# A change to a kernel

A Trainium2 kernel in raw Bass. Each change is traced through the code before it is run; then its result is given, and at the end why.

## The inputs

The reference program's inputs, by name, type and shape:

~~~text
x: float32 [128, 64, 128]
ctx_1024: float32 [128, 64, 128]
mask_BxS2_ff1: float32 [128, 64]
mask_BxS2_bk0: bool [128, 64]
g_xattn: float32 [4]
g_ffn: float32 [4]
L0_xattn_Wq: float32 [1024, 128]
L0_xattn_Wk: float32 [256, 128]
L0_xattn_Wv: float32 [256, 128]
L0_xattn_Wo: float32 [128, 1024]
L0_ffn_W_qkv: float32 [128, 384]
L0_ffn_b_qkv: float32 [384]
L0_ffn_W_gate: float32 [128, 8]
L0_ffn_b_gate: float32 [8]
L0_ffn_W_experts: float32 [8, 128, 128]
L0_ffn_b_experts: float32 [8, 128]
L1_xattn_Wq: float32 [128, 128]
L1_xattn_bq: float32 [128]
L1_xattn_Wk: float32 [128, 128]
L1_xattn_bk: float32 [128]
L1_xattn_Wv: float32 [128, 128]
L1_xattn_bv: float32 [128]
L1_xattn_Wo: float32 [128, 128]
L1_xattn_bo: float32 [128]
L1_ffn_sg: float32 [352, 128]
L1_ffn_su: float32 [352, 128]
L1_ffn_sd: float32 [128, 352]
L1_ffn_rg: float32 [7, 352, 128]
L1_ffn_ru: float32 [7, 352, 128]
L1_ffn_rd: float32 [7, 128, 352]
L1_ffn_wr: float32 [7, 128]
L1_ffn_rb: float32 [7]
L2_xattn_rms_scale: float32 [128]
L2_xattn_q_w: float32 [4, 128, 32]
L2_xattn_kv_w: float32 [2, 1, 128, 32]
L2_xattn_out_w: float32 [4, 32, 128]
L2_ffn_Wr: float32 [128, 8]
L2_ffn_br: float32 [8]
L2_ffn_W1: float32 [8, 128, 512]
L2_ffn_W2: float32 [8, 512, 128]
L3_xattn_Wq: float32 [128, 1024]
L3_xattn_Wk: float32 [128, 1024]
L3_xattn_Wv: float32 [128, 1024]
L3_xattn_Wo: float32 [1024, 128]
L3_ffn_W_r: float32 [128, 128]
L3_ffn_W_k: float32 [128, 128]
L3_ffn_W_v: float32 [128, 128]
L3_ffn_mu_r: float32 [128]
L3_ffn_mu_k: float32 [128]
~~~

## The kernel

This version passes the check below. Parts that the changes do not touch are left out, as marked.

~~~python
import itertools
from contextlib import ExitStack
import concourse.bass as bass
from concourse import mybir
ALU = mybir.AluOpType
ACT = mybir.ActivationFunctionType
F32 = mybir.dt.float32
F32R = mybir.dt.float32r
U8 = mybir.dt.uint8
U32 = mybir.dt.uint32
BF16 = mybir.dt.bfloat16
AX_X = mybir.AxisListType.X
P = 128
B, S, D = 128, 64, 128
NT = B * S // P
GT = 256
TPG = GT // P
BPG = GT // S
NG = B * S // GT
PAIRS = NG // 2
LN_EPS = 1e-5
RMS_EPS = 1e-6
F32_MIN = -3.4028234663852886e38
E_F32 = 2.718281828459045
MASK_FILL = -2.3819763e38
I_FF, E_FF1 = 352, 7
FFN2, E_FF2 = 512, 8
E_FF0 = 8
ROPE_D = 32
CREDIT = 64
SMALL = [
    ("gates", 8), ("ident", 128),
    ("l0x_wq", 1024), ("l0x_wk", 256), ("l0x_wv", 256), ("l0x_wo", 1024),
    ("l0f_wq", 128), ("l0f_wk", 128), ("l0f_wv", 128), ("l0f_bq", 1), ("l0f_bk", 1), ("l0f_bv", 64),
    ("l0f_wg", 8), ("l0f_bg", 8), ("l0f_we", 1024), ("l0f_be", 128),
    ("l1x_wq", 128), ("l1x_wk", 128), ("l1x_wv", 128), ("l1x_bq", 1), ("l1x_bk", 1), ("l1x_bv", 128),
    ("l1x_wo", 128), ("l1x_bo", 128),
    ("l1f_wg", 7), ("l1f_bg", 7), ("l1f_shared", 2 * 352 + 3 * 128),
    ("l2x_scale", 1), ("l2x_wq", 256), ("l2x_wk", 256), ("l2x_wv", 32), ("l2x_wo", 128),
    ("l2f_wg", 8), ("l2f_bg", 8),
    ("l3f_wr", 128), ("l3f_wk", 128), ("l3f_wv", 128), ("l3f_mur", 1), ("l3f_muk", 1),
    ("earlier", 64), ("rope", 256),
]
SMALL_AT, _n = {}, 0
for _name, _w in SMALL:
    SMALL_AT[_name] = (_n, _n + _w)
    _n += _w
SMALL_W = _n
LATE_AT = SMALL_AT["l0x_wq"][0]
FIRST_W = SMALL_AT["l0x_wo"][1]
LATE = ["l3x_wq", "l3x_wk", "l3x_wv", "l3x_wo"]
for _i, _name in enumerate(LATE):
    SMALL_AT[_name] = (LATE_AT + 1024 * _i, LATE_AT + 1024 * (_i + 1))
assert LATE_AT + 1024 * len(LATE) <= SMALL_AT["l1x_wq"][0]
EXPERT1 = 2 * I_FF + 3 * D
EXPERT1_UP = 4 * I_FF
EXPERT2 = FFN2 + 4 * D
HID1 = [(0, 128), (128, 128), (256, 96)]
CHUNK = 8
NCHUNK = NT // CHUNK
REGION = B * S + GT
TILES1 = 2 * B * S // GT + E_FF1 - 1
TILES2 = B * S // GT + E_FF2 - 1
ROWS1 = E_FF1 * REGION
ROWS = E_FF2 * REGION
XG = 2
XG1 = 4
WG = 3
UNIT0 = NG
POOL_HEADS = {"l0f": range(1, 16, 3), "l1x": range(1, 16, 2)}
class Layer:
    def __init__(self, n, name, order, uses, body_banks, heads=0, scale=1.0, cross=False,
                 experts=0, top=0):
        self.n, self.name, self.order, self.uses = n, name, order, uses
        self.body_banks = body_banks
        self.heads, self.scale, self.cross = heads, scale, cross
        self.experts, self.top = experts, top
# ... lines 78 to 87 stand in the diff
def stages(text):
    out = []
    for word in text.split():
        name = word.rstrip("+-")
        lag = word.count("+") - word.count("-")
        kind = name.rstrip("0123456789.")
        numbers = [int(k) for k in name[len(kind):].split(".")] if name != kind else [0]
        out.append(((kind, *numbers), lag))
    return out
def make_layers():
    attention = {"T": 2, "A": 2}
    narrow = {"T": 2, "A": 1}
    l0x = Layer(0, "l0x", stages(
        "L++ T0- F+ S0 T1- S1 A0- M++ Q0+ P0 K0+ N0 A1- Q1+ P1 Q2+ W0- N1 Q3+ W1- V0+"),
        attention, (6, 7), 16, 64 ** -0.5, True)
    l0f = Layer(1, "l0f", stages(
# ... lines 104 to 110 stand in the diff
        "L++ S0 F+ T0- Q+ P0 A0- K+ X0- M++ V+ W0-"),
        {"T": 1, "A": 1}, (6, 7), 4, 32 ** -0.5, True)
    l2f = Layer(5, "l2f", [], {}, (0, 1, 2, 3), experts=E_FF2, top=1)
    l3x = Layer(6, "l3x", stages(
        "F+ T0- S0 T1- P0 S1 Q2+ N0 Q0+ A0- K2+ Q1+ V0+ A1- P1 K0+ N1 W0- Q3+ K3+ L++ V2+ W1- M++ V3+ K1+ V1+"),
        attention, (6, 7), 16, 64 ** -0.5, True)
    l3f = Layer(7, "l3f", stages("KF L++ F+ M++ RF VF"), {}, (0, 1, 2))
    return [l0x, l0f, l1x, l1f, l2x, l2f, l3x, l3f]
class Group:
    def __init__(self, layer, pair, par):
        self.layer, self.pair, self.par = layer, pair, par
    def ahead(self, n):
        k = self.par + n
        return Group(self.layer, self.pair + k // 2, k % 2)
    def back(self, n):
        return self.ahead(-n)
    def tile(self, t):
        return self.pair * (2 * TPG) + (self.par * TPG + t)
class Step:
    def __init__(self, sem, layers, per):
        self.credit = max(CREDIT, 4 * max(per.values()))
        self.sem, self.per, self.base, n = sem, per, {}, self.credit
        for layer in layers:
            self.base[layer.n] = n
            n += per.get(layer.name, 0) * NG
        self.base[len(layers)] = n
    def after(self, g, k):
        per = self.per[g.layer.name]
        return g.pair * (2 * per) + (self.base[g.layer.n] + g.par * per + k + 1)
class DmaStep:
    def __init__(self, sems, layers, per):
        self.credit = max(CREDIT, 2 * max(per.values()))
        self.sems, self.per, self.base, n = sems, per, {}, self.credit
        for layer in layers:
            self.base[layer.n] = n
            n += per.get(layer.name, 0) * PAIRS
    def sem(self, g):
        return self.sems[g.par]
    def all(self, g):
        per = self.per[g.layer.name]
        return g.pair * per + (self.base[g.layer.n] + per)
class Ring:
    def __init__(self, slots, uses, base):
        self.slots, self.uses, self.base = slots, uses, base
        assert 2 * uses % len(slots) == 0
        self.total = NG * uses // len(slots)
    def bank(self, g, u):
        return self.slots[(g.par * self.uses + u) % len(self.slots)]
    def count(self, g, u):
        n = g.par * self.uses + u
        per_pair = 2 * self.uses // len(self.slots)
        return g.pair * per_pair + (self.base[self.slots[n % len(self.slots)]] + n // len(self.slots) + 1)
def build(nc, x_in, ctx_in, ctxT_in, mask1_in, mask2_in, small_in, late_in, w1_in, w2_in, out):
    layers = make_layers()
    L0X, L0F, L1X, L1F, L2X, L2F, L3X, L3F = layers
    base = {b: CREDIT for b in range(8)}
    bank_base = []
    for layer in layers:
        bank_base.append(dict(base))
        layer.front_ring = Ring((4,) if layer.mid else (4, 5), len(layer.front), dict(base))
        layer.body_ring = Ring(layer.body_banks, len(layer.body), dict(base))
        rings = [layer.front_ring, layer.body_ring]
        if layer.mid:
            layer.mid_ring = Ring((5,), len(layer.mid), dict(base))
            rings.append(layer.mid_ring)
        if layer.heads:
            layer.score_ring = Ring((0, 2), TPG, dict(base)) if layer is not L2X else Ring((0,), 1, dict(base))
            rings.append(layer.score_ring)
        for ring in rings:
            for b in ring.slots:
                base[b] += ring.total
    bank_base.append(dict(base))
    ctx = ExitStack()
    with ctx:
        def sb(name, shape, dt=F32):
            return ctx.enter_context(nc.sbuf_tensor(name, shape, dt))
        def step(name, **per):
            return Step(ctx.enter_context(nc.semaphore(name)), layers, per)
        def dma_step(name, **per):
            return DmaStep([ctx.enter_context(nc.semaphore(f"{name}{i}")) for i in range(2)], layers, per)
# ... lines 191 to 449 left out
        def traverse(eng, do, start, top2, top1, unrolled=()):
            for layer in layers:
# ... lines 452 to 458 left out
                def iteration(at, whole=False):
                    for item, lag in layer.order:
                        g = at.ahead(lag)
                        if whole or 0 <= g.pair < PAIRS:
                            do(layer, item, g)
                last = min(lag for _, lag in layer.order)
# ... lines 465 to 480 left out
        def _(sp):
# ... lines 482 to 525 left out
            def do(layer, item, g):
                if item == ("L", 0) and layer.cross:
# ... lines 528 to 531 left out
                    else:
                        u = len(layer.front) - 1
# ... lines 534 to 537 left out
                if item == ("QK", 0):
# ... lines 539 to 632 left out
        def _(pool):
# ... lines 634 to 733 left out
            def do(layer, item, g):
                if item == ("L", 0):
# ... lines 736 to 745 left out
                if item == ("QK", 0) and layer in (L0F, L1X):
# ... lines 747 to 764 left out
        def _(pe):
# ... lines 766 to 771 left out
            def last_uses(layer, kinds):
                return [v for v, item in enumerate(layer.front) if item[0] in kinds][-2:]
# ... lines 774 to 796 left out
            def mm3(o, weights, a, n, hi, lo):
                w_hi, w_lo = (part[:, a:a + n] for part in halves(weights))
# ... lines 799 to 801 left out
            def front(layer, item, g):
                ring = layer.mid_ring if item in layer.mid else layer.front_ring
# ... lines 804 to 809 left out
                if kind == "E":
# ... lines 811 to 817 left out
                if kind == "F":
# ... lines 819 to 826 left out
                if layer.cross and layer is not L2X and kind in ("QK", "K", "V"):
# ... lines 828 to 849 left out
                elif kind == "QK":
                    mm(o[:, 0:GT], w(layer.name + "_wq"), xT)
                    last = mm(o[:, GT:2 * GT], w(layer.name + "_wk"), cT if layer.cross else xT)
                elif kind == "V":
# ... lines 854 to 866 left out
                elif kind == "C":
# ... lines 868 to 870 left out
                elif kind == "Y":
                    wait_drained(ring, g, layer.use(("C", 0)))
# ... lines 873 to 896 left out
            def heads_turned(layer, g, u):
                ring, fr = layer.body_ring, layer.front_ring
                wait_drained(fr, g, layer.use(("V", 0)))
# ... lines 900 to 914 left out
            def do(layer, item, g):
                ring, fr = layer.body_ring, layer.front_ring
                kind = item[0]
                if kind in ("L", "M", "H", "P", "N", "D"):
                    return
                if item in layer.front or item in layer.mid:
                    front(layer, item, g)
# ... lines 922 to 924 left out
                if kind == "S":
# ... lines 926 to 928 left out
                    if t == 0:
                        for v in last_uses(layer, ("Q", "K", "QK")):
# ... lines 931 to 991 left out
                elif kind == "A":
                    t = item[1]
                    ut = layer.use(("T", t))
                    if t == 0:
                        for v in last_uses(layer, ("V",)):
# ... lines 997 to 1233 left out
        def _(act):
# ... lines 1235 to 1278 left out
            def do(layer, item, g):
                ring, fr = layer.body_ring, layer.front_ring
                kind = item[0]
                if kind == "L" and layer is L2X:
# ... lines 1283 to 1290 left out
                if kind == "M" and layer is L2X:
# ... lines 1292 to 1298 left out
                if kind in ("L", "M", "H", "N", "S", "D"):
                    return
                u = layer.use(item) if kind != "P" else None
                if kind == "F":
# ... lines 1303 to 1326 left out
                elif kind == "QK":
# ... lines 1328 to 1335 left out
                elif kind == "V" and layer in (L0X, L3X):
# ... lines 1337 to 1341 left out
                elif kind == "V" and layer is L0F:
# ... lines 1343 to 1350 left out
                elif kind == "V" and layer is L1X:
# ... lines 1352 to 1358 left out
                elif kind == "V" and layer is L2X:
# ... lines 1360 to 1369 left out
                elif kind == "C":
# ... lines 1371 to 1499 left out
        def _(dve):
# ... lines 1501 to 1726 left out
            def do(layer, item, g):
                ring, fr = layer.body_ring, layer.front_ring
                kind = item[0]
                u = layer.use(item) if kind not in ("L", "M", "H", "S", "P", "N", "D") else None
                if kind == "L":
# ... lines 1732 to 1734 left out
                elif kind == "M":
                    normalise(layer, g)
                elif kind == "F" and layer is L3F:
                    mix(g)
                elif kind == "F" and layer in split_layers:
# ... lines 1740 to 1774 left out
                elif kind == "R":
# ... lines 1776 to 1783 left out
                    wait_drained(layer.mid_ring, g, layer.use(("Y", 0)))
# ... lines 1785 to 1787 left out
                elif kind == "Y":
# ... lines 1789 to 1804 left out
                elif kind == "E":
# ... lines 1806 to 1810 left out
                    if j == 1:
                        wait_drained(layer.mid_ring, g, layer.use(("E", t, 0)))
# ... lines 1813 to 1948 left out
            def gate_pair(c):
# ... lines 1950 to 1952 left out
                order = first_e[:, 0:ne].unsqueeze(1).to_broadcast([P, CHUNK, ne])
# ... lines 1954 to 1959 left out
                for k, src in enumerate((logit, rest)):
# ... lines 1961 to 1964 left out
                    chain(dve.tensor_tensor(split(eq), split(eq), order, ALU.mult))
                    chain(dve.tensor_reduce(which, split(eq), AX_X, ALU.max))
                    chain(dve.tensor_tensor(pk, order, wide(which), ALU.is_equal))
# ... lines 1968 to 2219 left out
~~~

## The check

Each version is built for the chip and then run in the instruction-level simulator with its race detector on. The run must end, and the outputs must be finite and agree with the reference within bounds. A version can fail by a data race, a semaphore race, a deadlock, NaN or inf, wrong values, a read of memory that it has not written, or a refusal by the build. The simulator fills memory that was never written with NaN and refuses most reads of bytes that still belong to an earlier tile.

## Change 1, to the kernel above

~~~diff
--- before.py
+++ after.py
@@ -78,10 +78,10 @@
         self.front = []
         self.mid = []
         self.body = []
-        for item, lag in order:
+        for item, lag in sorted(order, key=lambda one: -max(one[1], 1)):
             if item[0] in ("L", "M", "H", "S", "P", "N", "D"):
                 continue
-            part = self.front if lag == 1 else self.mid if item[0] in ("C", "E", "Y") else self.body
+            part = self.front if lag >= 1 else self.mid if item[0] in ("C", "E", "Y") else self.body
             part.extend([item] * uses.get(item[0], 1))
     def use(self, item):
         return (self.front if item in self.front else self.mid if item in self.mid else self.body).index(item)
@@ -104,7 +104,7 @@
         "F+ S1 C G+ D1 L++ QK+ T0- E0.0 T1- P0 M++ E0.1 H+ A- E1.0 V+ P1 E1.1 R- S0+ D0+ Y"),
         {"T": 2}, (6, 7), 16, 8 ** -0.5, False, E_FF0, 2)
     l1x = Layer(2, "l1x", stages(
-        "F+ QK+ S1 L++ T0- T1- P0 A0- P1 M++ V+ S0+ X0- W0-"),
+        "S1 L++ T0- T1- P0 A0- P1 M++ V+ F++ QK++ S0+ X0- W0-"),
         narrow, (6, 7), 16, 8 ** -0.5, True)
     l1f = Layer(3, "l1f", [], {}, (0, 1, 2, 3), experts=E_FF1, top=2)
     l2x = Layer(4, "l2x", stages(
~~~

### Trace

1. The hunks alter the following.
- Hunk 1: `Layer.__init__` walks `sorted(order, key=lambda one: -max(one[1], 1))`, and `front` takes `lag >= 1`. This touches the lists that number uses of banks 4 to 7.
- Hunk 2: in `l1x`, F and QK go from lag 1 to lag 2 and move behind `V+`. `S1` becomes first. This touches the F and QK operands, the queries and the spread keys, and front banks 4 and 5.

2. Does the sort renumber other layers? The key is -1 for every lag of 1 or less and -2 for lag 2, and Python's sort is stable. In the printed orders of l0x, l0f, l2x, l3x and l3f, the lag-2 items are L and M only, which `continue` skips. Lag 1 meets both `lag == 1` and `lag >= 1`. Their lists stay identical, including l0f's `mid`.

3. The l1x lists come next. The lag-2 items sort as L, M, F, QK, followed by S1, T0, T1, P0, A0, P1, V, S0, X0, W0. `front` is F, QK, V, as before. `body` is T0 twice, T1 twice, A0, X0, W0, also as before. Without the `>=`, F and QK would have fallen into `body`. Ring uses, totals and `base` keep their values.

4. Does the issue order still match the ring numbers? `bank` gives (4,5)[(par*3+u)%2]. Even groups put F, QK, V in 4, 5, 4; odd groups use 5, 4, 5. At group g the order is V(g+1), F(g+2), QK(g+2).
- First trips: g=-2 issues F(0), QK(0), since V(-1) is filtered out. g=-1 issues V(0), F(1), QK(1).
- Middle, g=10: V(11), F(12), QK(12).
- End, with NG=32: g=29 issues V(30), F(31), QK(31); g=30 issues V(31) alone.
The stream is F, QK, V per group throughout, the same as `count` assumes: F(0) is 1 on bank 4, QK(0) 1 on bank 5, V(0) 2 on bank 4, F(1) 2 on bank 5, above the base.

5. Could a front use wait on a later one? F(g+2) reuses the bank of QK(g+1), QK(g+2) that of V(g+1), and V(g+2) that of F(g+2). Each predecessor is issued earlier. The bank-free waits close no cycle.

6. Does the prologue reach lag 2? `iteration` uses `at.ahead(lag)` with `0 <= g.pair < PAIRS`, and `L++` and `M++` already needed group 0 at at=-2. The minimum lag remains -1. The loop bounds are left out, but they already had to serve lags from -1 to 2.

7. Are the inputs of F(g+2) ready? L(g+2) and M(g+2) precede F(g+2) in the same string, so the producer comes first on every queue. Less time covers the load, which costs speed alone.

8. Does the context survive until V? The queue's L handler takes `u = len(layer.front) - 1`, which is V, index 2. L(g+3) is issued in the trip after QK(g+2), before V(g+2). With two parity slots it replaces group g+1, whose V(g+1) was issued the trip before. The slot declaration is left out; the old order also had L(g+2) issued while group g+1 awaited its QK and V, which requires at least two slots.

9. Are query and key buffers overwritten too early? Previously S0(g+1) preceded QK(g+2), and S1(g+1) followed it. Now QK(g+2) precedes both S0(g+1) and S1(g+1). S1(g) moved ahead of everything, and P1(g), its consumer, precedes QK(g+2). Parity buffers therefore lose group g only after S1(g) and P1(g) are issued, so either an explicit wait for S1(g) or an order through P1(g) stays satisfiable. With a single buffer, the evacuation of QK(g+2) would have to wait for S1(g+1), while S0(g+1) still needs the old contents. The declarations and waits (747 to 764, 1328 to 1335) are left out, so this is not proved.

10. Does S wait for its own operands? S at t=0 loops `last_uses(layer, ("Q", "K", "QK"))`, index 1. QK(g+1) is issued one trip before S0(g+1). S1 follows S0 of its group. For A, `last_uses(layer, ("V",))` is index 2; V(g+1) still precedes A0(g+1) by two trips. Neither value wait becomes circular.

11. Could counters mixing kinds shift? `Step.after` assumes a fixed order per group. S0 then S1, and F, QK, V keep theirs. A semaphore shared between QK and X0 or W0 would change order; none is printed for l1x.

12. Weighing: bank numbering, prologue and value waits all close. The riskiest access is the write of QK(g+2) operands against S(g+1) and S(g); the placement after `S1` and `P1` closes it for parity buffers. The residue is hidden buffer depth, which would surface as deadlock or a race. A pass is forecast.

Verdict before the run: it passes the check (chance of passing: 73 in 100).

### Result

The version passed the check.

## Why change 1 passed

A near version deadlocked:

~~~text
DeadlockException: Deadlock detected!
simulate(): machine quiescent with 5 timeline(s) still parked — deadlock:
  Core 0: PE waits for ACT, ACT waits for PE.
  The program has branches, so an instruction said to be still to come may never run.
  Core 0: PE is stuck at I-8419 (EventSemaphore, just before kernel.py:775): drained4 (Sem112) is 305 and must be >= 306. ACT I-28039 (Activation, kernel.py:1334) would add 1, but comes 2 instructions after I-28037, where ACT is stuck; 178 more instructions would add to it.
[cut]
~~~

From that version to this one:

~~~diff
--- before.py
+++ after.py
@@ -105,5 +105,5 @@
         {"T": 2}, (6, 7), 16, 8 ** -0.5, False, E_FF0, 2)
     l1x = Layer(2, "l1x", stages(
-        "S1 L++ T0- T1- P0 A0- P1 M++ F++ QK++ V+ S0+ X0- W0-"),
+        "S1 L++ T0- T1- P0 A0- P1 M++ V+ F++ QK++ S0+ X0- W0-"),
         narrow, (6, 7), 16, 8 ** -0.5, True)
     l1f = Layer(3, "l1f", [], {}, (0, 1, 2, 3), experts=E_FF1, top=2)
~~~

The easy place to break is the order in which l1x's front uses meet banks 4 and 5. `Ring.bank` and `Ring.count` number them F, QK, V within a group, group after group, and two slots make each use take the bank of the use two before it. QK(1) therefore takes bank 4 after V(0), and QK(2) takes bank 5 after V(1).

The passing string has `V+ F++ QK++`. Trip -1 issues V(0), F(1), QK(1), so the stream keeps the numbered order and every bank's predecessor is issued first. The sorted walk in `__init__` lists F, QK, V although V stands first in the string, and `lag >= 1` keeps F and QK in `front`.

The near version has `F++ QK++ V+`. Trip -1 then issues F(1), QK(1), V(0), so QK(1) needs the drain of V(0), which PE issues only afterwards. The message fits: PE is stuck on drained4, 305 against 306, and the ACT instruction that would add 1 comes after the point where ACT is stuck, with PE and ACT waiting for each other. That the pair is QK(1) and V(0) is likely; the message names no group.

The rule comes from the code: a ring use must be issued after the use whose bank it takes. No skill page decides this.

On a chip. No chip run of this version is shown, and a pass in the simulator leaves that open.

The trace in hindsight. The forecast was right. Steps 4 and 5 decided it: the issued stream F, QK, V per group equals the ring's numbering, and each predecessor is issued earlier.

Step 8 is false where it says "group g+1 awaited its QK and V". The old string begins `F+ QK+ S1 L++`, so QK(g+1) was issued before L(g+2) in the same trip and only V(g+1) remained.

Step 9 left buffer depth open on hidden declarations. The old order already issued QK(g+2) before S1(g+1); the pass settles the doubt in the simulator. Steps 6 and 11 also rested on left-out lines: the loop bounds and the shared semaphores.

To carry over. When a software-pipelined stage gets a larger lag, write out the issue order of all uses of its ring over two trips, and check that it equals the order in which the ring numbers them, so that no use waits for the drain of one issued later.
